# Four-deep expert-output gather and combine, with reordered scatter turns and late weight-chunk conversion

A Trainium2 kernel in raw Bass, reviewed for correctness before it was run.

## The reference

~~~python
import numpy as np
import jax
import jax.numpy as jnp
def _softmax(x, axis=-1):
    return jax.nn.softmax(x, axis=axis)
def _gelu(x):
    return jax.nn.gelu(x, approximate=True)
def _silu(x):
    return jax.nn.silu(x)
def _sigmoid(x):
    return jax.nn.sigmoid(x)
def _layernorm(x, axis=-1, eps=1e-05):
    m = jnp.mean(x, axis=axis, keepdims=True)
    v = jnp.var(x, axis=axis, keepdims=True)
    return (x - m) / jnp.sqrt(v + eps)
def _scatter_add(tgt, idx, src, axis=0):
    return tgt.at[idx].add(src)
def _segment_sum(src, seg, n):
    return jax.ops.segment_sum(src, seg, n)
kernel_name = 'mk_flamingo_gated_d1_seqx_r4_473252'
def setup_inputs(seed: int=0):
    np.random.seed(seed)
    _w = jnp.asarray
    def _rec_inputs():
        import jax
        import jax.numpy as jnp
        _rk = jax.random.key(seed)
        x = -0.0002928 + 1 * jax.random.normal(jax.random.fold_in(_rk, 1), (32, 128, 256), jnp.float32)
        _lenS = 128 - jax.random.randint(jax.random.fold_in(_rk, 7), (32,), 0, max(1, 128 // 4) + 1, jnp.int32)
        _lenS2 = 128 - jax.random.randint(jax.random.fold_in(_rk, 8), (32,), 0, max(1, 128 // 4) + 1, jnp.int32)
        _ctx_1024P = jax.random.normal(jax.random.fold_in(_rk, 11), (32, 16, 256), jnp.float32)
        _ctx_1024c = jax.random.dirichlet(jax.random.fold_in(_rk, 511), 0.3 * jnp.ones((16,), jnp.float32), (32, 128))
        _ctx_1024t = jnp.einsum('bsk,bkd->bsd', _ctx_1024c, _ctx_1024P)
        _ctx_1024t = _ctx_1024t * jax.lax.rsqrt(jnp.mean(jnp.square(_ctx_1024t)) + 1e-12) * 0.953939
        ctx_1024 = -1.39393e-06 + 0.999914 * (_ctx_1024t + 0.3 * jax.random.normal(jax.random.fold_in(_rk, 611), (32, 128, 256), jnp.float32))
        fside_1x16xSxS2_0 = 7.48737e-06 + 1.00011 * jax.random.normal(jax.random.fold_in(_rk, 13), (1, 16, 128, 128), jnp.float32)
        _validS = jnp.arange(128)[None, :] < _lenS[:, None]
        _validS2 = jnp.arange(128)[None, :] < _lenS2[:, None]
        _causal = jnp.tril(jnp.ones((128, 128), dtype=bool))
        mask_BxS2_bk0 = jnp.logical_not(jnp.broadcast_to(_validS2[:, :], (32, 128)))
        _g = jax.random.normal(jax.random.fold_in(_rk, 9001), (2, 1), jnp.float32)
        _g = jnp.sign(_g) * jnp.maximum(jnp.abs(_g), 1.0) + (_g == 0) * 1.0
        g_xattn = _g[0]
        g_ffn = _g[1]
        return (x, ctx_1024, fside_1x16xSxS2_0, mask_BxS2_bk0, g_xattn, g_ffn)
    x, ctx_1024, fside_1x16xSxS2_0, mask_BxS2_bk0, g_xattn, g_ffn = _rec_inputs()
    def _L0_xattn_setup():
        import jax, jax.numpy as jnp
        import numpy as np
        B, S, H, NH = (2, 512, 256, 16)
        HD = H // NH
        def _shape(x):
            b, s, _ = x.shape
            return x.reshape(b, s, NH, HD).transpose(0, 2, 1, 3)
        key = jax.random.key(seed)
        ks = jax.random.split(key, 12)
        query = jax.random.normal(ks[0], (B, S, H), dtype=jnp.float32)
        key_t = jax.random.normal(ks[1], (B, S, H), dtype=jnp.float32)
        value = jax.random.normal(ks[2], (B, S, H), dtype=jnp.float32)
        kpm = jax.random.randint(ks[3], (B, S), 0, 2).astype(bool)
        kpm = kpm.at[:, 0].set(False)
        bias = jax.random.normal(ks[4], (1, NH, S, S), dtype=jnp.float32)
        init = 0.02
        q_w = jax.random.normal(ks[5], (H, H), dtype=jnp.float32) * init
        k_w = jax.random.normal(ks[6], (H, H), dtype=jnp.float32) * init
        v_w = jax.random.normal(ks[7], (H, H), dtype=jnp.float32) * init
        o_w = jax.random.normal(ks[8], (H, H), dtype=jnp.float32) * init
        q_b = jnp.zeros((H,), jnp.float32)
        k_b = jnp.zeros((H,), jnp.float32)
        v_b = jnp.zeros((H,), jnp.float32)
        o_b = jnp.zeros((H,), jnp.float32)
        return {'query': query, 'key': key_t, 'value': value, 'key_padding_mask': kpm, 'bias': bias, 'q_w': q_w, 'q_b': q_b, 'k_w': k_w, 'k_b': k_b, 'v_w': v_w, 'v_b': v_b, 'o_w': o_w, 'o_b': o_b}
    _L0_xattn_all = _L0_xattn_setup()
    _L0_xattn_in = {k: v for k, v in _L0_xattn_all.items() if k in ('q_w', 'q_b', 'k_w', 'k_b', 'v_w', 'v_b', 'o_w', 'o_b')}
    del _L0_xattn_all
    def _L0_ffn_setup():
        import jax, jax.numpy as jnp
        import numpy as np
        B, S, DIM = (2, 512, 256)
        HID = 512
        E, NSH, TOPK = (8, 2, 2)
        def _ffn(x, w1, w2, w3):
            return jax.nn.silu(x @ w1.T) * (x @ w3.T) @ w2.T
        key = jax.random.key(seed)
        ks = jax.random.split(key, 8)
        sc = 0.02
        return {'x': jax.random.normal(ks[0], (B, S, DIM), jnp.float32), 'router_w': jax.random.normal(ks[1], (E, DIM), jnp.float32) * sc, 'expert_bias': jnp.zeros((E,), jnp.float32), 'w1': jax.random.normal(ks[2], (E, HID, DIM), jnp.float32) * sc, 'w3': jax.random.normal(ks[3], (E, HID, DIM), jnp.float32) * sc, 'w2': jax.random.normal(ks[4], (E, DIM, HID), jnp.float32) * sc, 'sw1': jax.random.normal(ks[5], (NSH, HID, DIM), jnp.float32) * sc, 'sw3': jax.random.normal(ks[6], (NSH, HID, DIM), jnp.float32) * sc, 'sw2': jax.random.normal(ks[7], (NSH, DIM, HID), jnp.float32) * sc}
    _L0_ffn_all = _L0_ffn_setup()
    _L0_ffn_in = {k: v for k, v in _L0_ffn_all.items() if k in ('router_w', 'expert_bias', 'w1', 'w3', 'w2', 'sw1', 'sw3', 'sw2')}
    del _L0_ffn_all
    return {'x': x, 'ctx_1024': ctx_1024, 'fside_1x16xSxS2_0': fside_1x16xSxS2_0, 'mask_BxS2_bk0': mask_BxS2_bk0, 'g_xattn': g_xattn, 'g_ffn': g_ffn, 'L0_xattn_q_w': _L0_xattn_in['q_w'], 'L0_xattn_q_b': _L0_xattn_in['q_b'], 'L0_xattn_k_w': _L0_xattn_in['k_w'], 'L0_xattn_k_b': _L0_xattn_in['k_b'], 'L0_xattn_v_w': _L0_xattn_in['v_w'], 'L0_xattn_v_b': _L0_xattn_in['v_b'], 'L0_xattn_o_w': _L0_xattn_in['o_w'], 'L0_xattn_o_b': _L0_xattn_in['o_b'], 'L0_ffn_router_w': _L0_ffn_in['router_w'], 'L0_ffn_expert_bias': _L0_ffn_in['expert_bias'], 'L0_ffn_w1': _L0_ffn_in['w1'], 'L0_ffn_w3': _L0_ffn_in['w3'], 'L0_ffn_w2': _L0_ffn_in['w2'], 'L0_ffn_sw1': _L0_ffn_in['sw1'], 'L0_ffn_sw3': _L0_ffn_in['sw3'], 'L0_ffn_sw2': _L0_ffn_in['sw2']}
def reference(x, ctx_1024, fside_1x16xSxS2_0, mask_BxS2_bk0, g_xattn, g_ffn, L0_xattn_q_w, L0_xattn_q_b, L0_xattn_k_w, L0_xattn_k_b, L0_xattn_v_w, L0_xattn_v_b, L0_xattn_o_w, L0_xattn_o_b, L0_ffn_router_w, L0_ffn_expert_bias, L0_ffn_w1, L0_ffn_w3, L0_ffn_w2, L0_ffn_sw1, L0_ffn_sw3, L0_ffn_sw2):
    import jax
    import jax.numpy as jnp
    def _L0_xattn_ref(query, key, value, key_padding_mask, bias, q_w, q_b, k_w, k_b, v_w, v_b, o_w, o_b):
        import jax, jax.numpy as jnp
        import numpy as np
        B, S, H, NH = (2, 512, 256, 16)
        HD = H // NH
        def _shape(x):
            b, s, _ = x.shape
            return x.reshape(b, s, NH, HD).transpose(0, 2, 1, 3)
        scale = HD ** (-0.5)
        q = _shape(query @ q_w.T + q_b)
        k = _shape(key @ k_w.T + k_b)
        v = _shape(value @ v_w.T + v_b)
        attn = jnp.einsum('bhqd,bhkd->bhqk', q, k) * scale + bias
        mask = key_padding_mask[:, None, None, :]
        attn = jnp.where(mask, -jnp.inf, attn)
        probs = jax.nn.softmax(attn, axis=-1)
        probs = jnp.where(mask, 0.0, probs)
        denom = jnp.maximum(probs.sum(axis=-1, keepdims=True), 1e-06)
        probs = probs / denom
        ctx = jnp.einsum('bhqk,bhkd->bhqd', probs, v)
        ctx = ctx.transpose(0, 2, 1, 3).reshape(query.shape[0], query.shape[1], H)
        return ctx @ o_w.T + o_b
    def _L0_ffn_ref(x, router_w, expert_bias, w1, w3, w2, sw1, sw3, sw2):
        import jax, jax.numpy as jnp
        import numpy as np
        B, S, DIM = (2, 512, 256)
        HID = 512
        E, NSH, TOPK = (8, 2, 2)
        def _ffn(x, w1, w2, w3):
            return jax.nn.silu(x @ w1.T) * (x @ w3.T) @ w2.T
        bs, sl, d = x.shape
        xf = x.reshape(-1, d)
        shared = jnp.zeros_like(xf)
        for i in range(sw1.shape[0]):
            shared = shared + _ffn(xf, sw1[i], sw2[i], sw3[i])
        logits = xf @ router_w.T + expert_bias
        rw, sel = jax.lax.top_k(logits, TOPK)
        rw = jax.nn.softmax(rw.astype(jnp.float32), axis=-1).astype(x.dtype)
        onehot = jax.nn.one_hot(sel, E, dtype=x.dtype)
        combine = jnp.einsum('tk,tke->te', rw, onehot)
        def body(acc, ew):
            e1, e3, e2, cw = ew
            acc = acc + cw[:, None] * _ffn(xf, e1, e2, e3)
            return (acc, None)
        out, _ = jax.lax.scan(body, jnp.zeros_like(xf), (w1, w3, w2, combine.T))
        out = out + shared
        return out.reshape(bs, sl, -1)
    x = x + jnp.tanh(g_xattn[0]) * _L0_xattn_ref(_layernorm(x, axis=-1), ctx_1024, ctx_1024, mask_BxS2_bk0, fside_1x16xSxS2_0, L0_xattn_q_w, L0_xattn_q_b, L0_xattn_k_w, L0_xattn_k_b, L0_xattn_v_w, L0_xattn_v_b, L0_xattn_o_w, L0_xattn_o_b)
    x = x + jnp.tanh(g_ffn[0]) * _L0_ffn_ref(_layernorm(x, axis=-1), L0_ffn_router_w, L0_ffn_expert_bias, L0_ffn_w1, L0_ffn_w3, L0_ffn_w2, L0_ffn_sw1, L0_ffn_sw3, L0_ffn_sw2)
    return x
_drawn_inputs = setup_inputs
def setup_inputs(seed=0):
    import zlib
    import numpy as np
    out = dict(_drawn_inputs(seed))
    spreads = {'L0_xattn_q_b': (0.0, 0.8),
     'L0_xattn_k_b': (0.0, 0.8),
     'L0_xattn_v_b': (0.0, 0.342),
     'L0_xattn_o_b': (0.0, 0.1),
     'L0_ffn_expert_bias': (0.0, 0.8)}
    factors = {'fside_1x16xSxS2_0': 7.041,
     'L0_xattn_q_w': 8.0,
     'L0_xattn_k_w': 8.0,
     'L0_ffn_router_w': 4.153,
     'L0_ffn_w1': 3.57,
     'L0_ffn_w3': 3.528,
     'L0_ffn_w2': 3.531}
    for name, (base, spread) in spreads.items():
        noise = np.random.default_rng([zlib.crc32(name.encode()), seed]).standard_normal(out[name].shape)
        drawn = base * np.exp(spread * noise) if base else spread * noise
        out[name] = jnp.asarray(drawn.astype(out[name].dtype))
    for name, factor in factors.items():
        out[name] = (out[name] * factor).astype(out[name].dtype)
    return out
~~~

## The kernel before

This version passed the check below.

Parts that the change does not touch are left out, as marked.

~~~python
from contextlib import ExitStack
import concourse.bass as bass
from concourse import mybir
import numpy as np
ALU = mybir.AluOpType
ACT = mybir.ActivationFunctionType
AX = mybir.AxisListType
F32 = mybir.dt.float32
F16 = mybir.dt.float16
BF16 = mybir.dt.bfloat16
I32 = mybir.dt.int32
U8 = mybir.dt.uint8
P = 128
B, S, D = 32, 128, 256
NH, HD = 16, 16
E, NSH, HID = 8, 2, 512
C = D // P
KC = HID // P
NPAIR = B // 2
QUAD = 4
NQ = NH // QUAD
W = 2 * P
SLOT_TILES = 40
HALF = NPAIR // 2
CHUNK = 1024
NCHUNK = 3 * (NSH + E)
PRE_CHUNKS = 0
ATT_CHUNKS = NPAIR
EPS = 1e-5
FRONT = 6
ZERO_ROWS = SLOT_TILES * W // (P * NPAIR)
LATE_CHUNKS = NCHUNK - NPAIR
CONSTS = 8
PICK_STEP, EXP_STEP, RANK_STEP, ROUTE_STEPS = 14, 15, 43, 54
MASK_Q, MASK_K = 60000.0, -60000.0
MAX_CLAMP = 60000.0
ROW_MASK, ROW_MAX = 64, 96
MASK_Q_TWICE = float(np.array([MASK_Q, MASK_Q], np.float16).view(np.float32)[0])
def build(nc, x, ctxT, bias_q, bias_t, mask, g_att, g_ffn, attw, qkb, vb, ob,
          rw, eb, wall, out):
    es = ExitStack()
    with es:
        def sb(name, shape, dt):
            return es.enter_context(nc.sbuf_tensor(name, shape, dt))
        def sem(name):
            return es.enter_context(nc.semaphore(name))
# ... lines 47 to 64 left out
        WBYTES = NCHUNK * CHUNK * 4
        ATT_AT = (PRE_CHUNKS + ATT_CHUNKS) * CHUNK * 4
        ARENA = 162 * 1024
# ... lines 68 to 88 left out
        QS = [carve([NH, 2 * S], F16, 2) for _ in range(2)]
        KS = [carve([NH, 2 * S], F16, 2) for _ in range(2)]
# ... lines 91 to 109 left out
        den = carve([2, NH], F32, 4)
        rden = carve([2, NH], F32, 4)
        on = carve([2, D], F32, 4)
        onh = carve([2 * C, S], F16, 2)
        onl = carve([2 * C, S], F16, 2)
        awh = carve([4, C, D], F16, 2)
        awl = carve([4, C, D], F16, 2)
        qkbias = carve([4], F32, 4)
        vbr = carve([D], F32, 4)
        obr = carve([D], F32, 4)
        mrow_raw = carve([S], U8, 1)
        mrow16 = carve([S], F16, 2)
        cursor[0] = WBYTES
        rows = [carve([2, D], F32, 4) for _ in range(2)]
        xh = [carve([C, W], F16, 2) for _ in range(2)]
        xl = [carve([C, W], F16, 2) for _ in range(2)]
        sil = [carve([HID], F32, 4) for _ in range(2)]
        hid = [carve([HID], F32, 4) for _ in range(2)]
        hlo = [carve([HID], F16, 2) for _ in range(2)]
        ysb = [carve([2, D], F32, 4) for _ in range(2)]
        srow = [carve([D], F32, 4) for _ in range(4)]
        rt = carve([9, B, E], F32, 4)
        yg_all = rt[:, 0:8].rearrange("p a b e -> p (a b e)").rearrange("p (n s d) -> p n s d", n=4, s=2)
        yg = [yg_all[:, 2], yg_all[:, 3]]
        pick = carve([B, E], F16, 2)
        tri = carve([P], F16, 2)
        ones = carve([P], F16, 2)
        iota_e = carve([E], F32, 4)
        iota_t = carve([SLOT_TILES], F32, 4)
        sm = carve([12, B], F32, 4)
        cnt = carve([8, E], F32, 4)
        cnt_i = carve([E], I32, 4)
        slots = carve([2, B], I32, 4)
        slot_idx = [carve([2], I32, 4) for _ in range(4)]
        te_f = carve([SLOT_TILES, E], F32, 4)
        te_s = carve([SLOT_TILES], F32, 4)
        te = carve([SLOT_TILES], I32, 4)
        pb = [es.enter_context(nc.psum_tensor(f"bank{i}", [P, 512], F32)) for i in range(8)]
        psT, psQ, psK, psC = pb[0], pb[1], pb[2], pb[3]
        psR = pb[6]
        q_scr = nc.dram_tensor("q_scr", (2, 2, D, 2 * S), F16).ap()
        k_scr = nc.dram_tensor("k_scr", (2, 2, D, 2 * S), F16).ap()
        m_scr = nc.dram_tensor("m_scr", (B, S), F16).ap()
        xslots = nc.dram_tensor("xslots", (SLOT_TILES * W, D), F32).ap()
        yslots = nc.dram_tensor("yslots", (SLOT_TILES * W, D), F32).ap()
        xsv, ysv = (a.rearrange("(t w p) d -> t p w d", w=2, p=P) for a in (xslots, yslots))
        x_in = [sem(f"x_in{q}") for q in range(4)]
        const_in = sem("const_in")
# ... lines 158 to 220 left out
        def front_parts(k):
# ... lines 222 to 225 left out
            return bth_f[:, bass.ts(k - 4, CHUNK)], btl_f[:, bass.ts(k - 4, CHUNK)]
        def weight_parts(w):
            return (wparts[:, bass.ds(w * (2 * CHUNK), CHUNK)],
                    wparts[:, bass.ds(w * (2 * CHUNK) + CHUNK, CHUNK)])
        def lows(n):
            return (n if n <= 2 else 2 if n <= 4 else n - 2) if isinstance(n, int) else n - 2
        def act_high(act, k, slot, dst):
            act.wait_ge(stage_in[slot], k)
            nc.scalar.activation(dst, stage[:, slot, :], ACT.Copy).then_inc(stage_hi, 1)
        def pool_low(pool, n, slot, hi, lo):
            pool.wait_ge(stage_hi, n)
            nc.gpsimd.tensor_tensor(lo, stage[:, slot, :], hi, ALU.subtract).then_inc(stage_lo, 1)
        def pair_loop(eng, body):
            body(0, 0, 0)
            body(1, 1, 0)
            with eng.Fori(1, NPAIR // 2 - 1) as k:
                body(2 * k, 0, k)
                body(2 * k + 1, 1, k)
            body(NPAIR - 2, 0, NPAIR // 2 - 1)
            body(NPAIR - 1, 1, NPAIR // 2 - 1)
        def known(i):
            return isinstance(i, int)
        def before(i, n):
            return i >= n if known(i) else True
        def upto(i, n):
            return i <= n if known(i) else True
        R1, RE, R2 = NPAIR, NPAIR + HALF, NPAIR + HALF + SLOT_TILES
        RTOT = R2 + (NPAIR - HALF)
        UE, U2 = 4 * HALF, 4 * HALF + 2 * SLOT_TILES
        UTOT = U2 + 4 * (NPAIR - HALF)
        route_const = sem("route_const")
# ... lines 257 to 259 left out
        th_ready = sem("th_ready")
        tl_ready = sem("tl_ready")
        router_mm = sem("router_mm")
        logit_ready = sem("logit_ready")
        route = sem("route")
        rank_mm = sem("rank_mm")
        exp_ready = sem("exp_ready")
        idx_ready = sem("idx_ready")
        dve_passed = sem("dve_passed")
        pool_passed = sem("pool_passed")
        pe_passed = sem("pe_passed")
        sp_passed = sem("sp_passed")
        srow_made = sem("srow_made")
        scattered = [sem(f"scattered{n}") for n in range(4)]
        h1_mm = sem("h1_mm")
        h3_mm = sem("h3_mm")
        sil_ready = sem("sil_ready")
        hid_ready = sem("hid_ready")
        hlo_ready = sem("hlo_ready")
        y_mm = sem("y_mm")
        y_added = sem("y_added")
        y_copied = sem("y_copied")
        y_out = [sem("y_out0"), sem("y_out1")]
        gathered = [sem("gathered0"), sem("gathered1")]
        comb_a = sem("comb_a")
        comb_b = sem("comb_b")
        res_out = sem("res_out")
        router_rows = sem("router_rows")
        LN_GROUPS = ((0, 8), (8, B - 8))
        def section(r):
            return "R" if r < R1 else "1" if r < RE else "E" if r < R2 else "2"
        def last_unit(r, sect=None):
            sect = sect or section(r)
            return {"1": 4 * (r - R1) + 3, "E": 2 * (r - RE) + UE + 1, "2": 4 * (r - R2) + U2 + 3}[sect]
        def steps(r, sect):
            if sect == "E":
                return [(2 * (r - RE) + UE + j, j, j == 1) for j in range(2)]
            u = 4 * (r - R1) if sect == "1" else 4 * (r - R2) + U2
            return [(u + j, j, j == 3) for j in range(4)]
        def moe_loop(eng, body):
            for a, b, sect, prev, nxt in ((R1, RE, "1", None, "E"), (RE, R2, "E", "1", "2"),
                                          (R2, RTOT, "2", "E", None)):
                n = (b - a) // 2
                body(a, 0, sect, prev, sect, 0)
                body(a + 1, 1, sect, sect, sect, 0)
                with eng.Fori(1, n - 1) as k:
                    body(2 * k + a, 0, sect, sect, sect, k)
                    body(2 * k + (a + 1), 1, sect, sect, sect, k)
# ... lines 308 to 310 left out
        def _(sp):
# ... lines 312 to 368 left out
            def body(i, p, k):
# ... lines 370 to 376 left out
                max_row(i, p, 1)
                wait_stage_slot(FRONT + i)
                load_stage(p, wall[bass.ds(i, 1)].rearrange("a p n -> (a p) n"))
                if upto(i, NPAIR - 2):
                    max_row(i + 1, 1 - p, 0)
            pair_loop(sp, body)
            for w in range(PRE_CHUNKS + ATT_CHUNKS, NCHUNK):
                wait_stage_slot(FRONT + w)
                load_stage(w % 2, wall[w])
            for s in range(4):
                sp.wait_ge(scattered[s], 8 * B)
            def load_rows(t, p):
                sp.wait_ge(tr_mm, t + RE - 1)
                sp.dma_start(rows[p], xsv[bass.ds(t, 1)].rearrange("a p w d -> (a p) w d")).then_inc(rows_in[p], 16)
            with sp.Fori(0, SLOT_TILES // 2) as k:
                load_rows(2 * k, 0)
                load_rows(2 * k + 1, 1)
            def store_out(n, j):
                sp.wait_ge(comb_b, n + 1)
                sp.dma_start(out[bass.ds(j, 1)].rearrange("a s d -> (a s) d"), xs[:, bass.ds(j, 1), :].rearrange("p a d -> p (a d)")).then_inc(res_out, 16)
            store_out(0, 0)
            store_out(1, 1)
            with sp.Fori(1, HALF) as m:
                for n in range(4):
                    store_out(4 * m - 2 + n, 2 * m + (n if n < 2 else n - 4 + B // 2))
# ... lines 402 to 405 left out
        def _(pool):
            nc.gpsimd.memset(ident[:, :], 0.0).then_inc(idents, 1)
            nc.gpsimd.memset(ident16[:, :], 0.0).then_inc(idents, 1)
            pool.wait_ge(idents, 2)
            nc.gpsimd.affine_select(out=ident[:, :], in_=ident[:, :], compare_op=ALU.not_equal, fill=1.0,
                                    base=0, pattern=[[-1, P]], channel_multiplier=1).then_inc(idents, 1)
# ... lines 412 to 418 left out
            def context_low(i, p):
                pool.wait_ge(ch_ready, i + 1)
                if before(i, 1):
                    pool.wait_ge(v_mm, i)
                nc.gpsimd.tensor_tensor(cl.rearrange("p c b t -> p (c b t)"), cf[p].rearrange("p c b t -> p (c b t)"),
                                        ch.rearrange("p c b t -> p (c b t)"), ALU.subtract).then_inc(cl_ready, 1)
            for k in range(FRONT + PRE_CHUNKS):
                hi, lo = front_parts(k) if k < FRONT else weight_parts(k - FRONT)
                if lo is not None:
                    pool_low(pool, k + 1, k % 2, hi, lo)
                if k == 1:
                    context_low(0, 0)
                if k == 3:
                    context_low(1, 1)
            def add_output_bias(i):
                pool.wait_ge(xn_ready, 2 * i + 2)
                for b in range(2):
                    xb = xs[:, bass.ds(2 * i + b, 1), :].rearrange("p a d -> p (a d)")
                    nc.gpsimd.tensor_tensor(xb, xb, obr, ALU.add).then_inc(xb_ready, 1)
            pool.wait_ge(setup_dve, 5)
            zv = xslots.rearrange("(n p r) d -> n p r d", p=P, r=ZERO_ROWS)
            pool.wait_ge(zeroed, 1)
            def prob_low(i, n):
                pool.wait_ge(prob_ready, 8 * i + n + 1)
                nc.gpsimd.tensor_tensor(flat(prob_lo[n % 4]), flat(prob[n % 4]), words_high(flat(prob[n % 4])),
                                        ALU.subtract).then_inc(prob_lo_pool, 1)
            add_output_bias(0)
            def body(i, p, k):
# ... lines 447 to 453 left out
                prob_low(i, 7)
                hi, lo = weight_parts(i)
                pool_low(pool, FRONT + i + 1, p, hi, lo)
                pool.dma_start(zv[bass.ds(i, 1)].rearrange("n p r d -> (n p) r d"),
                               zeros[:, :].unsqueeze(1).to_broadcast([P, ZERO_ROWS, D])).then_inc(zero_out, 16)
            pair_loop(pool, body)
            pool.wait_ge(x1_ready, B)
            nc.gpsimd.memset(tri, 1.0).then_inc(route_const, 1)
            nc.gpsimd.memset(ones, 1.0).then_inc(route_const, 1)
            nc.gpsimd.iota(iota_e, [[1, E]], base=0, channel_multiplier=0,
                           allow_small_or_imprecise_dtypes=True).then_inc(route_const, 1)
            nc.gpsimd.iota(iota_t, [[1, SLOT_TILES]], base=0, channel_multiplier=0,
                           allow_small_or_imprecise_dtypes=True).then_inc(route_const, 1)
            pool.wait_ge(route_const, 4)
            nc.gpsimd.affine_select(out=tri, in_=tri, compare_op=ALU.is_gt, fill=0.0, base=0,
                                    pattern=[[1, P]], channel_multiplier=-1).then_inc(route_const, 1)
            pool.wait_ge(route, ROUTE_STEPS)
            pool.wait_ge(zero_out, 16 * NPAIR)
            def indices(n, j, p, users, used):
                if used is not None:
                    pool.wait_ge(users[p], used)
                nc.gpsimd.tensor_copy(slot_idx[p], slots[:, :, bass.ds(j, 1)].rearrange("p s a -> p (s a)"))\
                    .then_inc(idx_ready, 1)
                pool.wait_ge(idx_ready, n + 1)
                pool.sem_inc(pool_passed, 1)
            def scatter(j, p, used):
                pool.wait_ge(srow_made, j + 1)
                indices(j, j, p, scattered, used)
                for s in range(2):
                    nc.gpsimd.indirect_dma_start(
                        xslots, bass.IndirectOffsetOnAxis(ap=slot_idx[p][:, s:s + 1], axis=0),
                        srow[p], None).then_inc(scattered[p], 16)
            def late_chunk(m, p):
                hi, lo = weight_parts(m + ATT_CHUNKS)
                pool_low(pool, m + (FRONT + ATT_CHUNKS + 1), p, hi, lo)
            def turn(k, used, chunks=True):
                for n in range(4):
                    if n % 2 == 0 and chunks:
                        late_chunk(2 * k + n // 2, n // 2)
                    scatter(4 * k + n, n, used)
            turn(0, None)
            with pool.Fori(1, LATE_CHUNKS // 2) as k:
                turn(k, 32 * k)
            for k in range(LATE_CHUNKS // 2, B // 4):
                turn(k, 32 * k, False)
            for s in range(2):
                pool.wait_ge(y_out[s], 16 * (SLOT_TILES // 2))
            def gather(n, j, p, half):
                if known(half) and half < 1:
                    indices(B + n, j, p, scattered, 8 * B)
                else:
                    pool.wait_ge(comb_b, n - 1)
                    indices(B + n, j, p, gathered, 32 * half)
                for s in range(2):
                    nc.gpsimd.indirect_dma_start(
                        yg[p][:, s, :], None, yslots,
                        bass.IndirectOffsetOnAxis(ap=slot_idx[p][:, s:s + 1], axis=0)).then_inc(gathered[p], 16)
            gather(0, 0, 0, 0)
            gather(1, 1, 1, 0)
            with pool.Fori(1, HALF) as m:
                for n in range(4):
                    gather(4 * m - 2 + n, 2 * m + (n if n < 2 else n - 4 + B // 2), n % 2, 2 * m - 1 + n // 2)
            gather(B - 2, B - 2, 0, B // 2 - 1)
            gather(B - 1, B - 1, 1, B // 2 - 1)
        @block.scalar
        def _(act):
            for dst, src in ((graw[:, 0:1], g_att.partition_broadcast(P)), (graw[:, 1:2], g_ffn.partition_broadcast(P)),
                             (mrow_raw[0:B, :], mask), (qkbias, qkb),
                             (vbr, vb.partition_broadcast(P)), (obr, ob.partition_broadcast(P)),
                             (rw_f[:, :, :], rw.rearrange("(c p) e -> p c e", p=P)), (ebr[:, :], eb.partition_broadcast(P))):
                act.dma_start(dst, src).then_inc(const_in, 16)
            act.wait_ge(const_in, 16 * CONSTS)
            nc.scalar.activation(gates[:, :], graw[:, :], ACT.Tanh).then_inc(setup_act, 1)
            nc.scalar.activation(rwh[:, :, :], rw_f[:, :, :], ACT.Copy).then_inc(setup_act, 1)
            def context_high(i, p, k):
                act.wait_ge(ctx_in[p], 16 * (k + 1))
                if before(i, 1):
                    act.wait_ge(v_mm, i)
                nc.scalar.activation(ch.rearrange("p c b t -> p (c b t)"), cf[p].rearrange("p c b t -> p (c b t)"),
                                     ACT.Copy).then_inc(ch_ready, 1)
            def xn_high(i):
                act.wait_ge(xt_mm, i + 1)
                if before(i, 1):
                    act.wait_ge(q_mm, i)
                nc.scalar.activation(xnh, psT[:, :].rearrange("p (b c t) -> p c b t", b=2, c=C),
                                     ACT.Copy).then_inc(xh_ready, 1)
            def proj_high(i, ps, parts, col, mm, sent, ready):
# ... lines 541 to 569 left out
            def normalise(i, group):
# ... lines 571 to 573 left out
                for b in range(2):
                    nc.scalar.activation(xn[:, b, :], xs[:, bass.ds(2 * i + b, 1), :].rearrange("p a d -> p (a d)"),
                                         ACT.Identity, bias=nmr[:, bass.ds(2 * i + b, 1)],
                                         scale=rstd[:, bass.ds(2 * i + b, 1)]).then_inc(xn_ready, 1)
            for k in range(FRONT + PRE_CHUNKS):
                hi, lo = front_parts(k) if k < FRONT else weight_parts(k - FRONT)
                if k == 0:
                    act.wait_ge(setup_dve, 3)
                act_high(act, 16 * (k // 2 + 1), k % 2, hi)
                if k == 1:
                    take_roots(1, *LN_GROUPS[0])
# ... lines 585 to 596 left out
            def body(i, p, k):
# ... lines 598 to 608 left out
                if upto(i, NPAIR - 3):
                    normalise(i + 2, 1 if not before(i, 2) else 2)
                if upto(i, NPAIR - 2):
                    v_high(i + 1, 1 - p)
# ... lines 613 to 619 left out
                if upto(i, NPAIR - 2):
                    max_row(i + 1, 0)
                act_high(act, 16 * (FRONT // 2 + k + 1), p, weight_parts(i)[0])
                if upto(i, NPAIR - 3):
                    qk_high(i + 2)
# ... lines 625 to 627 left out
            def split_high(r, p, sect=None):
                act.wait_ge(tr_mm, r + 1)
                if not (known(r) and r < 2):
                    if (sect or section(r - 2)) == "R":
                        act.wait_ge(router_mm, r - 1)
# ... lines 633 to 635 left out
            def write_rows(r, p):
                if not (known(r) and r < 2):
                    act.wait_ge(tr_mm, r - 1)
                for t in range(2):
# ... lines 640 to 646 left out
            split_high(0, 0)
            with act.Fori(1, NPAIR // 2) as k:
                write_rows(2 * k, 0)
                split_high(2 * k - 1, 1, "R")
                write_rows(2 * k + 1, 1)
                split_high(2 * k, 0, "R")
            split_high(NPAIR - 1, 1)
            act.wait_ge(route, EXP_STEP)
            nc.scalar.activation(sm[:, 5, :], sm[:, 4, :], ACT.Exp).then_inc(exp_ready, 1)
            split_high(R1, 0)
            def copy_y(t, p, k):
                act.wait_ge(y_mm, 2 * t + (UE + 2))
                if not (known(k) and k < 1):
                    act.wait_ge(y_out[p], 16 * k)
                nc.scalar.activation(flat(ysb[p]), pb[1 + 5 * p][:, :], ACT.Copy).then_inc(y_copied, 1)
                act.wait_ge(y_copied, t + 1)
                act.dma_start(ysv[bass.ds(t, 1)].rearrange("a p w d -> (a p) w d"), ysb[p]).then_inc(y_out[p], 16)
            def body(r, p, sect, prev, nxt, k):
                for u, j, last in steps(r, sect):
                    act.wait_ge(h1_mm, u + 1)
                    if not (known(u) and u < 2):
                        act.wait_ge(hid_ready, u - 1)
                    nc.scalar.activation(sil[j % 2], pb[2 + 2 * (j % 2)][:, :], ACT.Silu).then_inc(sil_ready, 1)
                    if last and nxt is not None:
                        split_high(r + 1, 1 - p, None if known(r) else sect)
                    if sect == "1" and j % 2 and not (known(r) and r - R1 >= LATE_CHUNKS // 2):
                        act_high(act, 16 * ((FRONT + ATT_CHUNKS) // 2 + p + 1) + 32 * k, j // 2,
                                 weight_parts(2 * r + (ATT_CHUNKS - 2 * R1 + j // 2))[0])
                    if j == 0 and prev == "E":
                        copy_y(r - 1 - RE, 1 - p, (r - 1 - RE) // 2 if known(r) else k if p else k - 1)
            moe_loop(act, body)
        @block.tensor
        def _(pe):
            mm = nc.tensor.matmul
            def transpose_xn(i):
                pe.wait_ge(xn_ready, 2 * i + 2)
                if before(i, 2):
                    pe.wait_ge(mrow_ready, 2 * i - 2)
                elif i == 1:
                    pe.wait_ge(xl_ready, 1)
                for b in range(2):
                    for c in range(C):
                        k = b * C + c
                        last = nc.tensor.transpose(psT[:, bass.ts(k, P)], xn[:, b, bass.ts(c, P)], ident[:, :])
                last.then_inc(xt_mm, 1)
            def project_qk(ps, j, act_h, act_l, done):
                for m in range(C):
                    for c in range(C):
                        for w, a in ((awh, act_h), (awh, act_l), (awl, act_h)):
                            last = mm(ps[:, bass.ts(m, 2 * S)], w[:, j, c, bass.ts(m, P)],
                                      a[:, c].rearrange("p b t -> p (b t)"),
# ... lines 698 to 710 left out
            def project_v(i):
# ... lines 712 to 719 left out
                last.then_inc(v_mm, 1)
            def scores(i, p, b, k, half):
                n = 4 * b + k
                bank = pb[4 + n % 2]
                if n == 0:
                    pe.wait_ge(qs_in[p], 48 * (half + 1))
                    pe.wait_ge(ks_in[p], 64 * (half + 1))
                if before(i, 1) or n >= 2:
                    pe.wait_ge(mx_ready, 8 * i + n - 1)
# ... lines 729 to 735 left out
            def transpose_max(i, b):
                pe.wait_ge(mclamp_ready, 2 * i + b + 1)
                if b == 0:
                    pe.wait_ge(xl_ready, min(i + 2, NPAIR) if known(i) else i + 2)
                elif before(i, 1):
                    pe.wait_ge(onl_ready, i)
                if before(i, 1) or b:
# ... lines 743 to 775 left out
            def transpose_out(i):
                pe.wait_ge(on_ready, 2 * i + 2)
                pe.wait_ge(mrow_ready, min(2 * i + 3, 2 * NPAIR) if known(i) else 2 * i + 3)
                for k in range(2 * C):
                    last = nc.tensor.transpose(psT[:, bass.ts(k, P)], on.rearrange("p b d -> p (b d)")[:, bass.ts(k, P)],
                                               ident[:, :])
                last.then_inc(ot_mm, 1)
            def project_out(i):
                pe.wait_ge(onl_ready, i + 1)
                pe.wait_ge(kl_ready, min(2 * i + 6, 2 * NPAIR) if known(i) else 2 * i + 6)
                for b in range(2):
                    for c in range(C):
# ... lines 788 to 810 left out
            for k in range(2):
                scores(0, 0, 1, k, 0)
            pe.wait_ge(stage_hi, FRONT)
            pe.wait_ge(stage_lo, lows(FRONT))
            def body(i, p, k):
                scores_t(i, p, 0)
# ... lines 817 to 863 left out
            pe.wait_ge(x1_ready, B)
            def transpose_rows(r, p, sect, half):
                if sect == "E":
                    pe.wait_ge(rows_in[p], 16 * (half + 1))
                elif sect == "R":
                    pe.wait_ge(router_rows, 2 * r + 2)
                else:
                    pe.wait_ge(rows_made, 2 * r + 2 * (1 - R1 if sect == "1" else 1 - R2 + HALF))
                if not (known(r) and r < 2):
                    pe.wait_ge(tl_ready, r - 1)
                for c in range(C):
# ... lines 875 to 878 left out
            def router(r, p):
                pe.wait_ge(tl_ready, r + 1)
                if not (known(r) and r < 2):
                    pe.wait_ge(logit_ready, r - 1)
                for t in range(2):
# ... lines 884 to 890 left out
            router(0, 0)
            with pe.Fori(1, NPAIR // 2) as k:
                transpose_rows(2 * k, 0, "R", k)
                router(2 * k - 1, 1)
# ... lines 895 to 901 left out
            mm(psR[:, B * E:], ones, flat(pick), start=True, stop=True).then_inc(rank_mm, 1)
            transpose_rows(R1, 0, "1", 0)
            def up(u, q, p, at, g):
                if not (known(u) and u < 2):
                    pe.wait_ge(hid_ready, u - 1)
                for j, done in ((0, h1_mm), (1, h3_mm)):
# ... lines 908 to 933 left out
            def wait_y_bank(r, sect=None):
                sect = sect or section(r - 2)
                if sect == "R":
                    pe.wait_ge(route, RANK_STEP)
                elif sect == "E":
                    pe.wait_ge(y_copied, r - 1 - RE)
                else:
                    pe.wait_ge(y_added, r - 1 - R1 if sect == "1" else r - 1 - R2 + HALF)
            def experts_at(t, n):
                return nc.values_load_multi_w_load_instructions(
# ... lines 944 to 948 left out
            def body(r, p, sect, prev, nxt, k):
                if sect == "E" and p == 0:
                    if known(k) and k < 1:
                        pe.wait_ge(route, ROUTE_STEPS)
                        pe.sem_inc(pe_passed, 1)
# ... lines 954 to 956 left out
                for u, j, last in steps(r, sect):
                    at = at_of[p] if sect == "E" else j // 2 * shared2
                    if j == 0:
                        pe.wait_ge(tl_ready, r + 1)
                        if known(r) and r == RE:
                            pe.wait_ge(stage_hi, FRONT + NCHUNK)
                            pe.wait_ge(stage_lo, lows(FRONT + NCHUNK))
                    up(u, j % 2, p, at, j % 2)
                    if last and nxt is not None:
                        transpose_rows(r + 1, 1 - p, nxt, 0 if nxt != sect else k + p)
                    if j == 1:
                        wait_y_bank(r, None if known(r) else sect)
                    if j:
                        down(u - 1, (j - 1) % 2, p, at_of[p] if sect == "E" else (j - 1) // 2 * shared2,
                             (j - 1) % 2, j == 1, False)
                    elif prev == "E":
                        at = at_of[0] if p else at_of[-1] if sect == "E" else at_of[1]
                        down(u - 1, 1, 1 - p, at, 1, False, True)
                    elif prev is not None:
                        down(u - 1, 1, 1 - p, shared2, 1, False, True)
            moe_loop(pe, body)
            down(UTOT - 1, 1, 1, shared2, 1, False, True)
        @block.vector
        def _(dve):
            V = nc.vector
# ... lines 982 to 1165 left out
            ln_scales(3, 0, B)
            with dve.Fori(0, NPAIR // 2) as k:
                for p in range(2):
                    split_low(2 * k + p, p)
                    logits(2 * k + p, p)
            dve.wait_ge(ln_ready, 3)
            shared_rows(R1, 0, 0)
            dve.wait_ge(logit_ready, NPAIR)
            dve.wait_ge(route_const, 5)
# ... lines 1175 to 1225 left out
            link(V.tensor_tensor(cnt[:, 4], ca, cnt[:, 1], ALU.subtract))
            link(V.tensor_scalar(cnt[:, 5], cnt[:, 4], float(W), None, ALU.mult))
            link(V.tensor_tensor(a, a, cnt[:, 5].unsqueeze(1).to_broadcast([P, B, E]), ALU.add))
            link(V.tensor_tensor(flat(a), flat(a), psR[:, 0:B * E], ALU.add))
            for k in range(2):
                link(V.tensor_tensor(rt[:, 8], rt[:, 2 + k], a, ALU.mult))
                link(V.tensor_reduce(sm[:, 6 + k], rt[:, 8], AX.X, ALU.add))
                link(V.tensor_copy(slots[:, k, :], sm[:, 6 + k]))
            link(V.tensor_tensor(te_f, iota_t.unsqueeze(2).to_broadcast([P, SLOT_TILES, E]),
                                 ca.unsqueeze(1).to_broadcast([P, SLOT_TILES, E]), ALU.is_ge))
            link(V.tensor_reduce(te_s, te_f, AX.X, ALU.add))
            link(V.tensor_scalar(te_s, te_s, float(E - 1), float(NSH), ALU.min, ALU.add))
            link(V.tensor_scalar(te_s, te_s, float(3 * 2 * CHUNK), None, ALU.mult))
            assert link(V.tensor_copy(te, te_s)) == ROUTE_STEPS
            dve.wait_ge(exp_ready, 1)
            link(V.tensor_scalar(sm[:, 8], sm[:, 5], 1.0, None, ALU.add))
            link(V.reciprocal(sm[:, 9], sm[:, 8]))
            link(V.tensor_scalar(sm[:, 10], sm[:, 9], gates[:, 1:2], None, ALU.mult))
            link(V.tensor_tensor(sm[:, 11], sm[:, 10], sm[:, 5], ALU.mult))
            def scatter_rows(j, n, used):
                if used is not None:
                    dve.wait_ge(scattered[n], used)
                make_rows(srow[n], j, srow_made)
            def combine(n, j, p, half):
                dve.wait_ge(gathered[p], 32 * (half + 1))
                V.scalar_tensor_tensor(out=row(j), in0=yg[p][:, 0, :], scalar=sm[:, 10, bass.ds(j, 1)], in1=row(j),
                                       op0=ALU.mult, op1=ALU.add).then_inc(comb_a, 1)
                dve.wait_ge(comb_a, n + 1)
                V.scalar_tensor_tensor(out=row(j), in0=yg[p][:, 1, :], scalar=sm[:, 11, bass.ds(j, 1)], in1=row(j),
                                       op0=ALU.mult, op1=ALU.add).then_inc(comb_b, 1)
            def add_shared(n, p):
                both = xs[:, bass.ds(2 * n, 2), :]
                V.scalar_tensor_tensor(out=both, in0=pb[1 + 5 * p][:, :].rearrange("p (t d) -> p t d", t=2),
                                       scalar=gates[:, 1:2], in1=both, op0=ALU.mult, op1=ALU.add).then_inc(y_added, 1)
            shared_rows(R1 + 1, 1, 1)
            split_low(R1, 0)
            for n in range(4):
                scatter_rows(n, n, None)
            def body(r, p, sect, prev, nxt, k):
                for u, j, last in steps(r, sect):
                    q = j % 2
                    dve.wait_ge(h3_mm, u + 1)
                    dve.wait_ge(sil_ready, u + 1)
                    if not (known(u) and u < 2):
                        dve.wait_ge(y_mm, u - 1)
                    V.tensor_tensor(hid[q], sil[q], pb[3 + 2 * q][:, :], ALU.mult).then_inc(hid_ready, 1)
                    dve.wait_ge(hid_ready, u + 1)
                    V.tensor_tensor(hlo[q], hid[q], words_high(hid[q]), ALU.subtract).then_inc(hlo_ready, 1)
                    if last and nxt is not None:
                        split_low(r + 1, 1 - p)
                    if j == 0 and prev in ("1", "2"):
                        dve.wait_ge(y_mm, u)
                        add_shared(r - 1 - R1 if prev == "1" else r - 1 - R2 + HALF, 1 - p)
                    if sect == "1" and not (known(r) and r == RE - 1):
                        scatter_rows(4 * r - (4 * R1 - 4 - j), j, 64 * k + (32 * p + 32))
                    if last and sect == "1" and not (known(r) and r + 2 >= RE):
                        shared_rows(r + 2, p, r + 2 - R1)
                    if last and sect == "E" and known(r) and r + 2 >= R2:
                        shared_rows(r + 2, p, r + 2 - R2 + HALF)
                    if last and sect == "2" and not (known(r) and r + 2 >= RTOT):
                        shared_rows(r + 2, p, r + 2 - R2 + HALF)
                if sect == "2":
                    if known(r) and r == R2:
                        combine(0, 0, 0, 0)
                        combine(1, 1, 1, 0)
                    else:
                        for n in range(4):
                            if n == 2:
                                dve.wait_ge(y_added, 2 * k + (p + HALF))
                            combine(8 * k + (4 * p - 2 + n), 4 * k + (2 * p + (n if n < 2 else n - 4 + B // 2)), n % 2,
                                    4 * k + (2 * p - 1 + n // 2))
            moe_loop(dve, body)
            dve.wait_ge(y_mm, UTOT)
            add_shared(NPAIR - 1, 1)
            dve.wait_ge(y_added, NPAIR)
            combine(B - 2, B - 2, 0, B // 2 - 1)
            combine(B - 1, B - 1, 1, B // 2 - 1)
def kernel(**inputs):
    import concourse.bacc as bacc
    from concourse.bass_utils import run_bass_kernel_spmd
    a = {k: np.asarray(v) for k, v in inputs.items()}
    con = np.ascontiguousarray
    def chunked(w):
        k, n = w.shape[-2:]
        w = w.reshape(*w.shape[:-2], k // P, P, n)
        return con(np.moveaxis(w, -2, -3)).reshape(*w.shape[:-3], P, (k // P) * n)
    def transposed(w):
        return np.swapaxes(w, -1, -2)
    aw = [chunked(transposed(a[f"L0_xattn_{k}_w"])) for k in "qkvo"]
    w1, w3, w2 = (np.concatenate([a[f"L0_ffn_s{k}"], a[f"L0_ffn_{k}"]]) for k in ("w1", "w3", "w2"))
    wall = np.stack([chunked(transposed(w)) for w in (w1, w3, w2)], axis=1).reshape(NCHUNK, P, CHUNK)
    fside = a["fside_1x16xSxS2_0"][0]
    def by_row(w):
        w = w.transpose(1, 0, 2).reshape(S, 2, CHUNK)
        return con(w.transpose(1, 0, 2))
    arrays = {
        "x": con(a["x"]),
        "ctxT": con(a["ctx_1024"].reshape(B * S, D).T),
        "bias_q": by_row(fside),
        "bias_t": by_row(transposed(fside)),
        "mask": con(a["mask_BxS2_bk0"]),
        "g_att": con(a["g_xattn"]),
        "g_ffn": con(a["g_ffn"]),
        "attw": con(np.stack([np.concatenate(aw[0:2], axis=1), np.concatenate(aw[2:4], axis=1)])),
        "qkb": con(np.stack([a["L0_xattn_q_b"], a["L0_xattn_k_b"]]).reshape(2 * C, P).T),
        "vb": con(a["L0_xattn_v_b"]),
# ... lines 1332 to 1337 left out
    args = {k: nc.dram_tensor(k, v.shape, mybir.dt.from_np(v.dtype), kind="ExternalInput").ap()
            for k, v in arrays.items()}
    args["out"] = nc.dram_tensor("out", (B, S, D), F32, kind="ExternalOutput").ap()
# ... lines 1341 to 1343 left out
~~~

## The change

The change deepens the pipeline that returns expert outputs to the tokens: `yg`, `gathered` and the use of `slot_idx` go from two buffers to four, so GpSimd can run four gathers ahead of VectorE. VectorE's combines move from the end of each round of the second shared-expert section into its four steps. In the first shared section, ScalarE converts the two late weight chunks at steps 0 and 1 instead of 1 and 3. GpSimd issues all four scatters of a turn before that turn's two chunk remainders, so token scatters no longer wait behind the weight conversion of their own turn.

~~~diff
--- before.py
+++ after.py
@@ -129,9 +129,9 @@
         ysb = [carve([2, D], F32, 4) for _ in range(2)]
         srow = [carve([D], F32, 4) for _ in range(4)]
         rt = carve([9, B, E], F32, 4)
         yg_all = rt[:, 0:8].rearrange("p a b e -> p (a b e)").rearrange("p (n s d) -> p n s d", n=4, s=2)
-        yg = [yg_all[:, 2], yg_all[:, 3]]
+        yg = [yg_all[:, n] for n in range(4)]
         pick = carve([B, E], F16, 2)
         tri = carve([P], F16, 2)
         ones = carve([P], F16, 2)
         iota_e = carve([E], F32, 4)
@@ -279,9 +279,9 @@
         y_mm = sem("y_mm")
         y_added = sem("y_added")
         y_copied = sem("y_copied")
         y_out = [sem("y_out0"), sem("y_out1")]
-        gathered = [sem("gathered0"), sem("gathered1")]
+        gathered = [sem(f"gathered{n}") for n in range(4)]
         comb_a = sem("comb_a")
         comb_b = sem("comb_b")
         res_out = sem("res_out")
         router_rows = sem("router_rows")
@@ -487,35 +487,38 @@
                 hi, lo = weight_parts(m + ATT_CHUNKS)
                 pool_low(pool, m + (FRONT + ATT_CHUNKS + 1), p, hi, lo)
             def turn(k, used, chunks=True):
                 for n in range(4):
-                    if n % 2 == 0 and chunks:
-                        late_chunk(2 * k + n // 2, n // 2)
                     scatter(4 * k + n, n, used)
+                for n in range(2 if chunks else 0):
+                    late_chunk(2 * k + n, n)
             turn(0, None)
             with pool.Fori(1, LATE_CHUNKS // 2) as k:
                 turn(k, 32 * k)
             for k in range(LATE_CHUNKS // 2, B // 4):
                 turn(k, 32 * k, False)
             for s in range(2):
                 pool.wait_ge(y_out[s], 16 * (SLOT_TILES // 2))
-            def gather(n, j, p, half):
-                if known(half) and half < 1:
-                    indices(B + n, j, p, scattered, 8 * B)
+            def gather(n, j, b, uses):
+                if known(uses) and uses < 1:
+                    indices(B + n, j, b, scattered, 8 * B)
                 else:
-                    pool.wait_ge(comb_b, n - 1)
-                    indices(B + n, j, p, gathered, 32 * half)
+                    pool.wait_ge(comb_b, n - 3)
+                    indices(B + n, j, b, gathered, 32 * uses)
                 for s in range(2):
                     nc.gpsimd.indirect_dma_start(
-                        yg[p][:, s, :], None, yslots,
-                        bass.IndirectOffsetOnAxis(ap=slot_idx[p][:, s:s + 1], axis=0)).then_inc(gathered[p], 16)
+                        yg[b][:, s, :], None, yslots,
+                        bass.IndirectOffsetOnAxis(ap=slot_idx[b][:, s:s + 1], axis=0)).then_inc(gathered[b], 16)
+            def gather_turn(m):
+                for n in range(4):
+                    gather(4 * m - 2 + n, 2 * m + (n if n < 2 else n - 4 + B // 2), (n + 2) % 4, m - 1 + (n + 2) // 4)
             gather(0, 0, 0, 0)
             gather(1, 1, 1, 0)
-            with pool.Fori(1, HALF) as m:
-                for n in range(4):
-                    gather(4 * m - 2 + n, 2 * m + (n if n < 2 else n - 4 + B // 2), n % 2, 2 * m - 1 + n // 2)
-            gather(B - 2, B - 2, 0, B // 2 - 1)
-            gather(B - 1, B - 1, 1, B // 2 - 1)
+            gather_turn(1)
+            with pool.Fori(2, HALF) as m:
+                gather_turn(m)
+            gather(B - 2, B - 2, 2, B // 4 - 1)
+            gather(B - 1, B - 1, 3, B // 4 - 1)
         @block.scalar
         def _(act):
             for dst, src in ((graw[:, 0:1], g_att.partition_broadcast(P)), (graw[:, 1:2], g_ffn.partition_broadcast(P)),
                              (mrow_raw[0:B, :], mask), (qkbias, qkb),
@@ -668,11 +671,11 @@
                         act.wait_ge(hid_ready, u - 1)
                     nc.scalar.activation(sil[j % 2], pb[2 + 2 * (j % 2)][:, :], ACT.Silu).then_inc(sil_ready, 1)
                     if last and nxt is not None:
                         split_high(r + 1, 1 - p, None if known(r) else sect)
-                    if sect == "1" and j % 2 and not (known(r) and r - R1 >= LATE_CHUNKS // 2):
-                        act_high(act, 16 * ((FRONT + ATT_CHUNKS) // 2 + p + 1) + 32 * k, j // 2,
-                                 weight_parts(2 * r + (ATT_CHUNKS - 2 * R1 + j // 2))[0])
+                    if sect == "1" and j < 2 and not (known(r) and r - R1 >= LATE_CHUNKS // 2):
+                        act_high(act, 16 * ((FRONT + ATT_CHUNKS) // 2 + p + 1) + 32 * k, j,
+                                 weight_parts(2 * r + (ATT_CHUNKS - 2 * R1 + j))[0])
                     if j == 0 and prev == "E":
                         copy_y(r - 1 - RE, 1 - p, (r - 1 - RE) // 2 if known(r) else k if p else k - 1)
             moe_loop(act, body)
         @block.tensor
@@ -1245,10 +1248,10 @@
             def scatter_rows(j, n, used):
                 if used is not None:
                     dve.wait_ge(scattered[n], used)
                 make_rows(srow[n], j, srow_made)
-            def combine(n, j, p, half):
-                dve.wait_ge(gathered[p], 32 * (half + 1))
+            def combine(n, j, p, uses):
+                dve.wait_ge(gathered[p], 32 * (uses + 1))
                 V.scalar_tensor_tensor(out=row(j), in0=yg[p][:, 0, :], scalar=sm[:, 10, bass.ds(j, 1)], in1=row(j),
                                        op0=ALU.mult, op1=ALU.add).then_inc(comb_a, 1)
                 dve.wait_ge(comb_a, n + 1)
                 V.scalar_tensor_tensor(out=row(j), in0=yg[p][:, 1, :], scalar=sm[:, 11, bass.ds(j, 1)], in1=row(j),
@@ -1283,24 +1286,23 @@
                     if last and sect == "E" and known(r) and r + 2 >= R2:
                         shared_rows(r + 2, p, r + 2 - R2 + HALF)
                     if last and sect == "2" and not (known(r) and r + 2 >= RTOT):
                         shared_rows(r + 2, p, r + 2 - R2 + HALF)
-                if sect == "2":
-                    if known(r) and r == R2:
-                        combine(0, 0, 0, 0)
-                        combine(1, 1, 1, 0)
-                    else:
-                        for n in range(4):
-                            if n == 2:
-                                dve.wait_ge(y_added, 2 * k + (p + HALF))
-                            combine(8 * k + (4 * p - 2 + n), 4 * k + (2 * p + (n if n < 2 else n - 4 + B // 2)), n % 2,
-                                    4 * k + (2 * p - 1 + n // 2))
+                    if sect == "2" and known(r) and r == R2:
+                        if last:
+                            combine(0, 0, 0, 0)
+                            combine(1, 1, 1, 0)
+                    elif sect == "2":
+                        if j == 2:
+                            dve.wait_ge(y_added, 2 * k + (p + HALF))
+                        combine(8 * k + (4 * p - 2 + j), 4 * k + (2 * p + (j if j < 2 else j - 4 + B // 2)), (j + 2) % 4,
+                                2 * k + (p - 1 + (j + 2) // 4))
             moe_loop(dve, body)
             dve.wait_ge(y_mm, UTOT)
             add_shared(NPAIR - 1, 1)
             dve.wait_ge(y_added, NPAIR)
-            combine(B - 2, B - 2, 0, B // 2 - 1)
-            combine(B - 1, B - 1, 1, B // 2 - 1)
+            combine(B - 2, B - 2, 2, B // 4 - 1)
+            combine(B - 1, B - 1, 3, B // 4 - 1)
 def kernel(**inputs):
     import concourse.bacc as bacc
     from concourse.bass_utils import run_bass_kernel_spmd
     a = {k: np.asarray(v) for k, v in inputs.items()}
~~~

## The check

The check is the build for the chip, then a run in the instruction-level simulator with its race detector on. The run must end, and the outputs must be finite and agree with the reference within bounds. The ways it can end:

A. it passes
B. a data race: two accesses to the same memory (SBUF, PSUM or DRAM) that nothing orders, a PSUM bank conflict among them
C. a semaphore race: a wait that different increments can meet, or an increment or clear that is not ordered with a wait and can change what the wait sees
D. deadlock or hang: instructions wait on each other for ever, whether the build finds the cycle, the simulator stops, or the run times out
E. NaN or inf turns up in an output or on the way
F. wrong values: finite, but they differ from the reference by more than the check allows
G. a read of memory that was never written or still holds another tile's data, or an access out of bounds
H. the build refuses the kernel: no space, an operand or instruction that the hardware rules do not allow, or a check of the builder such as low-precision accumulation
I. the chip stops the program with an error

## The review, before the run

**Gather buffers and indices.** The gather sequence number is `4m-2+n`. Modulo 4 this is `(n + 2) % 4`, and divided by 4 it is `m - 1 + (n + 2) // 4`, as written.
- The peeled `gather_turn(1)` makes gathers 2 and 3 (buffers 2, 3, use 0) and 4 and 5 (buffers 0, 1, use 1). `uses` is an int there, so the first-use branch is chosen correctly.
- `Fori(2, HALF)` reaches gather 29. The tail makes 30 and 31 on buffers 2 and 3 with use 7, which equals `B // 4 - 1`.
- Rows visited are 0, 1, then for each m `2m, 2m+1, 2m+14, 2m+15`, then 30, 31. Every row occurs once.

**Reuse of `yg[b]`.** Gather n overwrites what combine n-4 read. `pool.wait_ge(comb_b, n - 3)` is met when combine n-4 has finished its second operation, and that operation follows `comb_a`. Gather 4 waits for 1, which is correct.

**Reuse of `slot_idx[b]`.** The first use waits for `scattered[b]` at `8 * B` = 256, which is 8 turns × 2 DMAs × 16. That also holds for buffers 2 and 3. Later uses wait for `gathered[b]` at `32 * uses`.

**`gathered` counts.** Each use adds 32. Only one use per semaphore can be in flight, because the next is issued after the previous total is reached. The Trainium skill's "DMA: Bandwidth & Descriptors" warns of overlapping DMAs filling each other's count; here both DMAs of a use are awaited together.

**New memory under `yg[0]` and `yg[1]`.** These are `rt` slices 0 to 3, routing scratch. The shape fits: 8·32·8 = 2048 = 4·2·256. The visible routing operations on `rt` are linked up to `ROUTE_STEPS`, which GpSimd awaits before any scatter. The routing operations after that use `sm` and `gates` only. Part of the routing code is not shown, so this place deserves the least trust. Any such use would still have to come after the whole expert section to collide.

**Combines inside the steps.** With q = r - R2 = 2k+p, the combine number is 4q-2+j, its buffer `(j + 2) % 4`, and its use q-1+(j+2)//4. These match the gathers.
- Steps 2 and 3 touch rows 2q+14 and 2q+15. `add_shared` writes that pair at step 0 of the same round. The wait at `j == 2` for `y_added` ≥ q+8 covers it.
- Steps 0 and 1 touch rows below 16, whose `add_shared` was issued by step 0 of round RE, the first of the expert section. TensorE's `wait_y_bank` at RE+1 needs `y_added` ≥ 8, and VectorE learns of it through later matmul semaphores.
- `shared_rows(r + 2)` in round q reads pair q+10, which no combine touches until round q+3.
- `store_out` keeps the same sequence.

**Deadlock in section 2.** Combine 0 stays after the last step of round R2. It needs all of `y_out`, and tile 39 is copied by ScalarE at step 0 of R2. After that GpSimd depends only on earlier combines. Combine 2 at R2+1 needs gather 2, which waits for no combine.

**Scatter turns.** Turn k's scatters need `srow_made` up to 4k+4, made by VectorE in round k-1 or before the loop. Turn k's chunks then need ScalarE's steps 0 and 1 of round k. VectorE's round k waits for turn k's scatters, which follow chunks of turn k-1, hence ScalarE's round k-1. ScalarE's round k waits for loads that need turn k-1's remainders, whose scatters need VectorE's round k-2. All edges point backwards.

**Chunk counts.** `LATE_CHUNKS` is 14: seven turns of two chunks against seven ScalarE rounds of two. Slot j holds chunk 16+2(r-R1)+j, and its wait is 16·(12+p)+32k for both slots. `stage_hi` and `stage_lo` keep their order and totals.

**Earlier ScalarE writes into the old attention area.** `h1_mm` ≥ 1 already follows `tl_ready` ≥ R1+1, hence routing and attention. The visible VectorE work left unordered is `scatter_rows` and the `hid` and `hlo` work of the first steps, all of which writes above `WBYTES`.

**Build and numerics.** Two more semaphores and the same arithmetic; neither raises a concern.

Chances: A 0.90, B 0.03, C 0.01, D 0.025, E 0.005, F 0.015, G 0.005, H 0.005, I 0.005.

Forecast: A

## The result

The version passed the check.

## Which parts matter

Each of these was run through the same check:

- the change without its part at lines 283 to 283 (from `gathered = [sem("gathered0"), sem("gathered1")]`) of the kernel before: was refused by the build ("IndexError: list index out of range /   line 405, in build: @block.gpsimd /   line 516, in _: gather_turn(1)")
- the change without its part at lines 491 to 517 (from `if n % 2 == 0 and chunks:`) of the kernel before: deadlocked ("DeadlockException: Deadlock detected! / simulate(): machine quiescent with 42 timeline(s) still parked — deadlock: /   core 0 I-1008: parked on SemWait { wait: SyncWait { sync_type: semaphore, id: 202, ant_name: Some("comb_b"), wait_mode: sem_ge_reg, wait_value: None, wait_reg: Some("Pool_tmp_1004") }, receive_overhead_ns: 8 }")
- the change without its part at lines 1249 to 1250 (from `def combine(n, j, p, half):`) of the kernel before: passed the check

## Why

**Both engines must number gathers and combines alike.** GpSimd's gather and VectorE's combine meet through a buffer, a semaphore and a use count.
- GpSimd issues gather `4 * m - 2 + n` on buffer `(n + 2) % 4`, use `m - 1 + (n + 2) // 4`.
- VectorE combines `8 * k + (4 * p - 2 + j)` on buffer `(j + 2) % 4`, use `2 * k + (p - 1 + (j + 2) // 4)`.
- Both equal the sequence number modulo 4 and divided by 4. The tails, 30 and 31 on buffers 2 and 3, use `B // 4 - 1` = 7.

One run with a part left out shows what this agreement carries. With GpSimd's old block and VectorE's new numbering, the program deadlocked with a Pool wait on `comb_b`.
- GpSimd's order there is gathers 0 to 3, then gather 4. Gathers 2 and 3 go to the old buffers 0 and 1 and need `comb_b` at 1 and 2.
- VectorE's order is combines 0 and 1, then combine 2, which waits for `gathered[2]` to reach 32.
- No old gather increments `gathered[2]`, so combine 2 never starts and `comb_b` stays at 2. Gather 4 needs 3, and GpSimd parks in the trip m = 1. The printed register wait fits a wait inside a loop.

That block also held the scatter turns. They are not the cause of that deadlock: GpSimd waits on `comb_b` only in `gather`, after every turn has been issued.

With only two `gathered` semaphores the build stopped inside `gather_turn(1)` with an index error. Its first gather is number 2, on buffer 2. Without the part at `def combine` the version passed, since that part only renames `half` to `uses`.

**Reuse of `yg[b]`.** `pool.wait_ge(comb_b, n - 3)` holds gather n until combine n-4 has finished its second read. A larger subtraction would let the DMA overwrite rows still being read (not run).

**Reuse of `slot_idx[b]`.** The first use waits for `scattered[b]` at 8·32 = 256, which is eight scatters of two DMAs of 16. Peeling `gather_turn(1)` keeps `uses` a Python integer there. Left inside the loop, gathers 2 and 3 would take the other branch, with `comb_b` targets of -1 and 0 and a `gathered` target of 0 (not run).

**Rows in the combine steps.** At round q, steps 2 and 3 touch rows 2q+14 and 2q+15. `add_shared(q + 7)` writes that pair at step 0, and the wait at `j == 2` asks for `y_added` ≥ q+8, exactly its count.

**Scatter turns and late chunks.** Round q of VectorE waits for the scatters of turn q, which follow the chunks of turn q-1 and so ScalarE's round q-1. Those need earlier rounds only. Seven turns of two chunks match seven ScalarE rounds of two, and slot j waits for 16·(12+p)+32k, the load that holds its chunk.

**Not settled.** No run changes the scatter order alone, or ScalarE's chunk steps alone. `yg[0]` and `yg[1]` now lie over `rt` slices 0 to 3. The visible routing operations on `rt` end by `ROUTE_STEPS`, which GpSimd awaits, but part of the routing is left out. There the pass itself is the evidence.

## On a chip

Up to four gathers of two DMAs may now be outstanding, as many as the scatters, with four buffers, already allowed. The Trainium skill's "Debugging Trainium Hangs" lists too many descriptors on the Pool queue as a cause of hangs; nothing shown measures this on a chip for this kernel.

## The review in hindsight

The review was right. The deciding step was to reduce both sides to the sequence number: the gather's "`(n + 2) % 4`" and "`m - 1 + (n + 2) // 4`", then VectorE's "combine number is 4q-2+j", with "These match the gathers." The deadlock of the version with GpSimd's old block confirms that this agreement is needed.

The check that `uses` is an int in the peeled turn was also well placed, because that sends gathers 2 and 3 to the `scattered` wait.

The review named the routing scratch under `yg[0]` and `yg[1]` as least trusted. The pass shows no collision there, and the review's fallback argument, that any such use would have to come after the whole expert section, limited the doubt sensibly. Its backward-edge argument for the scatter turns agrees with the pass, but no run isolates it. No real flaw stands out.

## What to carry to other kernels

When a ring between two engines is deepened, reduce buffer and use count to the sequence number on both sides, first uses and tails included, and require them to be equal. A run here with one side on the old numbering deadlocked: the consumer's semaphore was never incremented, and the producer parked on the consumer's count. Check that each per-buffer list has the new depth, which a run here with two semaphores failed at build.
